# A change to a kernel

A Trainium2 kernel in raw Bass. Each change is traced through the code before it is run; then its result is given, and at the end why.

## The inputs

The reference program's inputs, by name, type and shape:

~~~text
L0_attn_x: float32 [4, 512, 128]
L0_attn_W_state: float32 [128, 128]
L0_attn_b_state: float32 [128]
L0_attn_W_gate: float32 [128, 128]
L0_attn_b_gate: float32 [128]
L0_ffn_ln1_w: float32 [128]
L0_ffn_ln1_b: float32 [128]
L0_ffn_in_proj_w: float32 [384, 128]
L0_ffn_in_proj_b: float32 [384]
L0_ffn_out_proj_w: float32 [128, 128]
L0_ffn_out_proj_b: float32 [128]
L0_ffn_ln2_w: float32 [128]
L0_ffn_ln2_b: float32 [128]
L0_ffn_router_w: float32 [8, 128]
L0_ffn_w1: float32 [8, 128, 256]
L0_ffn_w2: float32 [8, 256, 128]
L1_attn_w_qkv: float32 [128, 3072]
L1_attn_b_qkv: float32 [3072]
L1_attn_w_out: float32 [1024, 128]
L1_attn_b_out: float32 [128]
L1_ffn_Wp1: float32 [128, 128]
L1_ffn_bp1: float32 [128]
L1_ffn_Wp2: float32 [128, 8]
L1_ffn_bp2: float32 [8]
L1_ffn_W1: float32 [8, 128, 256]
L1_ffn_b1: float32 [8, 256]
L1_ffn_W2: float32 [8, 256, 128]
L1_ffn_b2: float32 [8, 128]
L1_ffn_Wo: float32 [128, 128]
L1_ffn_bo: float32 [128]
~~~

## The kernel

This version passes the check below. Parts that the changes do not touch are left out, as marked.

~~~python
from contextlib import ExitStack
import numpy as np
import concourse.bass as bass
from concourse import mybir
ALU = mybir.AluOpType
ACT = mybir.ActivationFunctionType
F32 = mybir.dt.float32
I32 = mybir.dt.int32
X = mybir.AxisListType.X
P = 128
B, T, D = 4, 512, 128
CH = T // P
BD = B * D
H0, HD0 = 16, 8
E = 8
F = 256
FT = F // P
H1, HD1 = 16, 64
PAIRS = H1 // 2
UNIT = 256
UNITS = B * T // UNIT
# ... lines 22 to 29 stand in the diff
ATT_EXP_STEP = 88
ROUTER_EXP_STEP = 198
GATE_TANH_STEP = 160
MOE_STEP = 200
MOE_PERIOD = 9
MOE_LAG = 12
MISC_BANKS = 4
MISC = ([("xnT", 0, 0), ("px", 0, 0)]
        + [(kind, c, 0) for c in range(1, CH) for kind in ("xnT", "px")]
# ... lines 39 to 42 left out
def build(nc, ins, out):
    with ExitStack() as ctx:
        def sb(name, *shape, dt=F32):
            return ctx.enter_context(nc.sbuf_tensor(name, list(shape), dt))
        def sem(name):
            return ctx.enter_context(nc.semaphore(name))
        bank = [ctx.enter_context(nc.psum_tensor(f"bank{i}", [P, 512], F32)) for i in range(8)]
        ident = sb("ident", P, P)
# ... lines 51 to 55 left out
        w1 = sb("w1", P, E * F)
# ... lines 57 to 59 left out
        w_qkv = sb("w_qkv", P, 3, H1 * HD1)
        bqk = sb("bqk", P, 2, PAIRS)
        bq8 = sb("bq8", P, PAIRS)
        bv_row = sb("bv_row", P, H1 * HD1)
        w_out = sb("w_out", P, PAIRS, D)
        own_token = sb("own_token", P, TB)
        w_p1 = sb("w_p1", P, P)
        w_p2 = sb("w_p2", P, E)
        b_p1 = sb("b_p1", P, 1)
        b_p2 = sb("b_p2", 1, E)
        w_o = sb("w_o", P, D)
        rows1 = sb("rows1", P, 2 * D)
        pos = sb("pos", P, UNITS + 1, P)
        falling = sb("falling", P, E)
        exps = sb("exps", P, B)
        def over(tensor, shape, first=0):
            flat = tensor[:]
            while len(flat.shape) > 2:
                flat = flat.rearrange("p a b c -> p a (b c)" if len(flat.shape) == 4 else "p a b -> p (a b)")
            names = "abcd"[:len(shape)]
            flat = flat[:, first:first + int(np.prod(shape))]
            return flat.rearrange(f"p ({' '.join(names)}) -> p {' '.join(names)}", **dict(zip(names, shape)))
        x_tok = sb("x_tok", P, CH, B, D)
# ... lines 83 to 91 left out
        z_tok = sb("z_tok", P, CH, B, D)
        hnT = sb("hnT", P, CH, B, P)
        heads_words = sb("heads_words", P, CH * B * 3 * D + CH * 10 * D)
# ... lines 95 to 99 left out
        sums_words = sb("sums_words", P, 2 * CH * BD)
# ... lines 101 to 107 left out
        x1 = sb("x1", P, CH, B, D)
# ... lines 109 to 114 left out
        gates = sb("gates", P, CH * B, E)
        r16 = sb("r16", P, 8, CH * B)
        xn2_tok = over(xnT, (CH, B, D))
        xn2T = sb("xn2T", P, UNITS + 1, UNIT)
        a1 = sb("a1", P, B)
# ... lines 120 to 132 stand in the diff
        d_late = sem("late_weights_loaded")
        d_exp = sem("chosen_experts_loaded")
        d_out = sem("output_stored")
        ident_zero = sem("ident_zeroed")
        consts = sem("constants_ready")
        vec = sem("vector_step")
# ... lines 139 to 164 left out
        xn2T_done = sem("xn2T_written")
        bc_done = sem("scaled_biases_ready")
        p1_ready = sem("policy_hidden_ready")
        a1_ready = sem("policy_gelu_ready")
# ... lines 169 to 175 left out
        z1_ready = sem("ffn1_sum_ready")
# ... lines 177 to 179 left out
        qT = over(heads_words, (UNIT, H1), CH * B * 3 * D)
        kT = over(sums_words, (UNIT, H1))
        xc = sb("xc", P, UNIT)
        posb = sb("posb", P, PAIRS, P)
        vt = over(xn_tok, (2, H1 * HD1))
# ... lines 185 to 216 stand in the diff
        @block.sync
        def _(sp):
            xs = ins["x"].rearrange("b (c p) d -> p c b d", p=P)
            for c in range(CH):
                sp.dma_start(x_tok[:, c], xs[:, c]).then_inc(d_x[c], 16)
                if c == 0:
# ... lines 223 to 225 left out
                    for dst, name in early:
                        sp.dma_start(dst, ins[name]).then_inc(d_early, 16)
            sp.dma_start(w1[:], ins["w1"]).then_inc(d_moe, 16)
            sp.dma_start(w2[:], ins["w2"]).then_inc(d_moe, 16)
            late = [(w_out[:], "w_out"), (bqk[:], "bqk"), (rows1[:], "rows1"), (w_p1[:], "w_p1"),
                    (w_p2[:], "w_p2"), (b_p1[:], "b_p1"), (b_p2[:], "b_p2"), (w_o[:], "w_o"),
                    (w_qkv[:], "w_qkv"), (pos[:], "pos"), (bv_row[:], "bv_row"), (own_token[:], "own_token")]
            for dst, name in late:
                sp.dma_start(dst, ins[name]).then_inc(d_late, 16)
            sp.wait_ge(hg_ready, FT * CH * E)
            wide = [HD1, UNIT // TB, TB * H1]
# ... lines 237 to 276 stand in the diff
            nc.gpsimd.memset(ident[:], 0.0).then_inc(ident_zero, 1)
            nc.gpsimd.memset(exps[:], -0.5).then_inc(consts, 1)
            gp.wait_ge(ident_zero, 1)
            nc.gpsimd.affine_select(out=ident[:], in_=ident[:], compare_op=ALU.not_equal, fill=1.0, base=0,
                                    pattern=[[-1, P]], channel_multiplier=1).then_inc(consts, 1)
            nc.gpsimd.memset(zero_state[:], 0.0).then_inc(consts, 1)
            for e in range(E):
                nc.gpsimd.memset(falling[:, e:e + 1], float(E - e)).then_inc(consts, 1)
            gp.wait_ge(consts, 3)
            steps = [0]
            def norm(ln, c, src, dst):
                gp.wait_ge(var_ready, ln * CH + c + 1)
                nc.gpsimd.tensor_tensor(rstd[:, ln, c, :], var[:, ln, c, :], exps[:], ALU.pow).then_inc(pool, 1)
                steps[0] += 1
                gp.wait_ge(pool, steps[0])
                for b in range(B):
                    nc.gpsimd.tensor_scalar(dst[:, c, b, :], src[:, c, b, :], mv[:, ln, c, b, 0:1],
                                            rstd[:, ln, c, b:b + 1], ALU.subtract, ALU.mult).then_inc(normed, 1)
# ... lines 295 to 302 left out
            for c in range(CH):
                gp.wait_ge(misc_free, MISC_AT[("qkv", c, B - 1)] + 1)
                n = 0
                for s in range(B):
                    q = qkv[:, c, s:s + 1, 0:D].broadcast_to([P, s + 1, D])
                    ins_ = nc.gpsimd.tensor_tensor(prod[:, c, n:n + s + 1, :], q, qkv[:, c, 0:s + 1, D:2 * D], ALU.mult)
# ... lines 309 to 315 left out
            for c in range(CH):
                gp.wait_ge(prob_ready, c + 1)
                n = 0
                for s in range(B):
                    for u in range(s + 1):
                        prb = sc[:, c, s, u, :].unsqueeze(2).broadcast_to([P, H0, HD0])
                        dst = att[:, c, 0, :] if s == 0 else prod[:, c, n, :]
                        ins_ = nc.gpsimd.tensor_tensor(
# ... lines 324 to 329 left out
            nc.gpsimd.memset(xn2T[:, UNITS, :], 0.0).then_inc(empty_unit, 1)
            for c in range(CH):
                norm(3, c, x_tok, xn2_tok)
                gp.wait_ge(normed, (3 * CH + c + 1) * B)
                if c == 0:
                    gp.wait_ge(bc_done, 1)
                nc.gpsimd.tensor_tensor(
                    xnb2[:, c], xn2_tok[:, c], rows1[:, D:2 * D].unsqueeze(1).broadcast_to([P, B, D]),
                    ALU.add).then_inc(xnb2_ready, 1)
            def positions_of(chunk):
# ... lines 340 to 357 stand in the diff
                n = MISC_AT[use]
                if n >= MISC_BANKS:
                    pe.wait_ge(misc_free, n - MISC_BANKS + 1)
                return misc_bank(use)
            def turn(dst, src):
                for b in range(B):
                    mm = pe.transpose(dst[:, b * P:(b + 1) * P], src[:, b, :], ident[:])
                return mm
# ... lines 366 to 368 left out
            def proj_px(c):
                dst = fill(("px", c, 0))
# ... lines 371 to 389 left out
            def per_token(use, lhs, rhs, n):
                dst = fill(use)
                for b in range(B):
                    mm = pe.matmul(dst[:, b * n:(b + 1) * n], lhs[:, b, :], rhs, start=(b == 0), stop=(b == B - 1),
                                   skip_group_check=True)
# ... lines 395 to 416 left out
            def mix_out(i):
# ... lines 418 to 421 left out
                for f in range(FT):
                    for b in range(B):
                        mm = pe.matmul(bank[5 + i % 2][:, b * D:(b + 1) * D],
# ... lines 425 to 427 left out
            def turn_state(c):
# ... lines 429 to 431 left out
                turn(bank[7], state[:, c]).then_inc(sT_ready, 1)
            def turn_xn2(c):
                pe.wait_ge(normed, B * (3 * CH + c + 1))
                pe.wait_ge(sT_free, c + 1)
                turn(bank[7], xn2_tok[:, c]).then_inc(xn2T_ready, 1)
# ... lines 437 to 445 left out
                    turn_xn2(i // E - 1)
            turn_state(CH - 1)
            turn_xn2(CH - 1)
            pe.wait_ge(xn2T_done, CH)
# ... lines 450 to 537 stand in the diff
                if b >= 2:
                    pe.wait_ge(r_done, b - 1)
                for f in range(FT):
                    mm = pe.matmul(bank[5 + b % 2][:], ew[:, b, F + f * D:F + (f + 1) * D], hg1[:, b, f, :],
                                   start=(f == 0), stop=(f == FT - 1))
                mm.then_inc(r_ready, 1)
# ... lines 544 to 552 stand in the diff
                for c in range(CH):
                    if t == ATT_EXP_STEP + 6 * c:
                        act.wait_ge(sc_ready, c + 1)
                        nc.scalar.activation(sc[:, c].rearrange("p a b h -> p (a b h)"),
                                             sc[:, c].rearrange("p a b h -> p (a b h)"), ACT.Exp,
                                             scale=float(HD0) ** -0.5).then_inc(pe_ready, 1)
                    if t == GATE_TANH_STEP + c:
                        act.wait_ge(misc_free, MISC_AT[("gate", c, 0)] + 1)
                        nc.scalar.activation(tg[:, c], tg[:, c], ACT.Tanh, scale=0.5).then_inc(tg_ready, 1)
                    if t == MOE_STEP + MOE_PERIOD * E * (c + 1) + MOE_LAG:
                        act.wait_ge(z_ready, c + 1)
                        nc.scalar.activation(tz[:, c], x1[:, c], ACT.Tanh, scale=0.5).then_inc(tz_ready, 1)
                if t == ROUTER_EXP_STEP:
                    act.wait_ge(lg_ready, 1)
                    nc.scalar.activation(ex[:], ex[:], ACT.Exp).then_inc(ex_ready, 1)
                i, r = divmod(t - MOE_STEP, MOE_PERIOD)
                if 0 <= i < CH * E and r in (0, 4):
                    n = FT * i + r // 4
# ... lines 571 to 573 left out
                    nc.scalar.activation(hg[:, n % 4, :], bank[1 + n % 4][:], ACT.Gelu).then_inc(hg_ready, 1)
            for t in range(T):
                act.wait_ge(chain_sum, t + 1)
                nc.scalar.activation(state[:, t // P, :, t % P], bank[0][:, 0:B], ACT.Tanh).then_inc(chain_state, 1)
                side(t)
# ... lines 579 to 629 stand in the diff
            def own(ins_):
                count[0] += 1
                ins_.then_inc(vec, 1)
                return count[0]
            def stats_of(ln, c, src, b):
                own(nc.vector.bn_stats(stats[:, ln, c, b, :], src[:, c, b, :]))
            def aggr_of(ln, c, b, done):
                dve.wait_ge(vec, done)
                return own(nc.vector.bn_aggr(mv[:, ln, c, b, :], stats[:, ln, c, b, :]))
            def variance(ln, c, done):
                dve.wait_ge(vec, done)
                nc.vector.tensor_scalar(var[:, ln, c, :], mv[:, ln, c, :, 1], EPS, None, ALU.add).then_inc(var_ready, 1)
# ... lines 642 to 644 left out
            def flat(t):
                return t.rearrange("p b t -> p (b t)")
            def ln_stats(ln, c, src):
# ... lines 648 to 650 left out
                base = count[0] - B
                for b in range(B):
                    last = aggr_of(ln, c, b, base + b + 1)
# ... lines 654 to 697 left out
            def side():
# ... lines 699 to 722 left out
                for c in range(CH):
                    dve.wait_ge(qk_prod, c + 1)
                    n = 0
                    for s in range(B):
                        last = own(nc.vector.tensor_reduce(
# ... lines 728 to 732 left out
                    last = own(nc.vector.tensor_reduce(mx0[:, c], sc[:, c].rearrange("p s u h -> p s h u"), X, ALU.max))
# ... lines 734 to 739 left out
                for c in range(CH):
                    yield from until(ATT_EXP_STEP + 6 * c + 1)
                    dve.wait_ge(pe_ready, c + 1)
                    last = own(nc.vector.tensor_reduce(rs0[:, c], sc[:, c].rearrange("p s u h -> p s h u"), X, ALU.add))
# ... lines 744 to 840 left out
                last = [None] * B
                for i in range(CH * E):
# ... lines 843 to 845 left out
                    for b in range(B):
                        if e:
                            dve.wait_ge(vec, last[b])
                        ins_ = nc.vector.scalar_tensor_tensor(
# ... lines 850 to 869 left out
            for t in range(T):
# ... lines 871 to 879 left out
                nc.vector.tensor_tensor(bank[0][:, 0:B], px[:, t // P, :, t % P], prev, ALU.add).then_inc(chain_sum, 1)
                slot[0] = t
                next(work, None)
            slot[0] = 10 ** 6
            for _ in work:
                pass
# ... lines 886 to 894 stand in the diff
            dve.wait_ge(vec, m)
            m = own(nc.vector.tensor_tensor(eq, lgs, rt[:, 2, :, 0:1].broadcast_to([1, B, E]), ALU.is_equal))
            dve.wait_ge(vec, m)
            m = own(nc.vector.tensor_tensor(eq, eq, falling[0:1, :].unsqueeze(1).broadcast_to([1, B, E]), ALU.mult))
            dve.wait_ge(vec, m)
# ... lines 900 to 958 stand in the diff
                nc.vector.tensor_scalar(rT[:, b, :], bank[5 + b % 2][:], ew[:, b, 2 * F + 2:2 * F + 3], None,
                                        ALU.add).then_inc(r_done, 1)
# ... lines 961 to 977 stand in the diff
    ang = (p * div).astype(np.float32)
    pe = np.zeros((T, HD1), np.float32)
    pe[:, 0::2] = np.sin(ang)
    pe[:, 1::2] = np.cos(ang)
    both = np.concatenate([pe.T, pe.T], 0).reshape(P, CH, P)
    return np.concatenate([both.repeat(2, 1), both[:, :1]], 1)
def block_masks():
    own = np.zeros((HD1, TB, H1), np.float32)
    own[np.arange(TB), np.arange(TB)] = 1.0
# ... lines 987 to 989 left out
def kernel(**inputs):
# ... lines 991 to 993 left out
    def rows(*vs):
# ... lines 995 to 1003 left out
    data = {
# ... lines 1005 to 1016 left out
        "w_out": a["L1_attn_w_out"].reshape(PAIRS, P, D).transpose(1, 0, 2),
        "w_p1": a["L1_ffn_Wp1"], "w_p2": a["L1_ffn_Wp2"], "b_p1": a["L1_ffn_bp1"][:, None],
        "b_p2": a["L1_ffn_bp2"][None, :], "w_o": a["L1_ffn_Wo"],
        "rows1": rows(a["L1_attn_b_out"], a["L1_ffn_bo"]),
        "experts": experts, "pos": positions(),
    }
    nc = bacc.Bacc("TRN2", target_bir_lowering=False, num_devices=1)
    arrays, ins = {}, {}
    for name, v in data.items():
# ... lines 1026 to 1032 stand in the diff
~~~

## The check

Each version is built for the chip and then run in the instruction-level simulator with its race detector on. The run must end, and the outputs must be finite and agree with the reference within bounds. A version can fail by a data race, a semaphore race, a deadlock, NaN or inf, wrong values, a read of memory that it has not written, or a refusal by the build. The simulator fills memory that was never written with NaN and refuses most reads of bytes that still belong to an earlier tile.

## Change 1, to the kernel above

~~~diff
--- before.py
+++ after.py
@@ -22,8 +22,7 @@
 TB = P // H1
 KB = UNIT // TB
 MB = KB // 4
-PROJ = 12
-PR_USES = PROJ + 2
+OB = MB // 2
 EPS = 1e-5
 NEG = -3.0e38
 MASKED = -1.0e30
@@ -120,13 +119,12 @@
         rt = sb("rt", 1, 6, B, E)
         sel = sb("sel", 1, B, dt=I32)
         ew = sb("ew", P, B, 2 * F + 3)
-        hg1 = over(sums_words, (B, FT, T))
-        rT = over(z_tok, (B, T))
+        hg1 = over(heads_words, (B, FT, T))
+        rT = over(heads_words, (B, T), B * FT * T)
         xnb2 = over(px, (CH, B, D))
-        z1 = over(w1, (CH, B, D))
+        z1 = over(x1, (CH, B, D))
         tz1 = over(state, (CH, B, D))
         s_all = over(hnT, (CH, B, D))
-        y_all = over(s_all, (CH, B, D))
         d_x = [sem(f"x_loaded{c}") for c in range(CH)]
         d_early = sem("early_weights_loaded")
         d_moe = sem("moe_weights_loaded")
@@ -185,32 +183,47 @@
         vb = over(w2, (KB, HD1))
         sc1 = over(heads_words, (KB, H1), CH * B * 3 * D + UNIT * H1)
         m1 = over(heads_words, (3, KB), CH * B * 3 * D + UNIT * H1 + KB * H1)
-        pex = over(w1, (2, 4, P)).rearrange("p r k (t g) -> p r k t g", t=TB)
-        ptT = over(w1, (2, 4, P), 8 * P)
+        pex = over(w1, (4, 4, P)).rearrange("p r k (t g) -> p r k t g", t=TB)
+        ptT = over(heads_words, (2, 4, P))
         onT = over(z_tok, (UNIT, PAIRS))
         v_dram = nc.dram_tensor("v_by_token", (2, P, H1 * HD1), F32, kind="Internal").ap()
         S, TR, O, PR = bank[0:2], bank[2:4], [bank[4], bank[7]], bank[5:7]
+        FB = [bank[2], bank[3], bank[4], bank[7]]
         empty_unit = sem("empty_unit_ready")
         masks_in = sem("masks_loaded")
         xc_ready = sem("unit_staged")
         posb_ready = sem("positions_ready")
-        pr_ready = sem("projection_ready")
-        pr_free = sem("projection_read")
+        q_ready = sem("q_projected")
+        q_free = sem("q_copied")
+        k_ready = sem("k_projected")
+        k_free = sem("k_copied")
+        v_ready = sem("v_projected")
+        v_free = sem("v_copied")
         v_out = sem("v_stored")
         v_in = sem("v_by_block_loaded")
         vb_free = sem("v_by_block_used")
+        v_made = sem("v_of_next_unit_made")
         score = sem("scores_ready")
         sc_max = sem("block_scores_ready")
         sc_sub = sem("unit_scores_centred")
         sc_exp = sem("unit_exp_ready")
         prob = sem("unit_probs_ready")
         small = sem("softmax_step")
-        spread = sem("probs_spread")
+        spread_v = sem("vector_spread_probs")
+        spread_p = sem("gpsimd_spread_probs")
         turned = sem("probs_turned")
         tcopy = sem("turned_probs_copied")
         pvd = sem("pv_ready")
-        ocopy = sem("pv_copied")
-        y_done = sem("chunk_output_ready")
+        even_copied = sem("values_of_even_blocks_copied")
+        odd_copied = sem("values_of_odd_blocks_copied")
+        s_ready = sem("attention_output_ready")
+        s_free = sem("attention_output_read")
+        gated = sem("output_step")
+        y_done = sem("unit_output_ready")
+        def copy_of(n, half, h):
+            src = O[n % 2][half * HD1:(half + 1) * HD1, :].rearrange("p (k t q h) -> p k t q h", k=4, t=TB, h=2)
+            dst = onT[h * HD1:(h + 1) * HD1, n * 64:(n + 1) * 64, :].rearrange("p (k j t) q -> p k j (t q)", k=4, j=2)
+            return dst[:, :, half, :], src[:, :, :, :, h].rearrange("p k t q -> p k (t q)")
         block = ctx.enter_context(nc.Block())
         def misc_bank(use):
             return bank[1 + MISC_AT[use] % MISC_BANKS]
@@ -237,40 +250,47 @@
             for dst, name in ((qT, "mask_q"), (kT, "mask_k")):
                 sp.dma_start(dst[HD1:P].rearrange("p (k t) h -> p k (t h)", t=TB),
                              ins[name].unsqueeze(1).broadcast_to(wide)).then_inc(masks_in, 16)
+            sp.wait_ge(empty_unit, 1)
+            sp.wait_ge(xn2T_done, 1)
+            sp.dma_start(xc[:], xn2T[:, 0, :]).then_inc(xc_ready, 16)
+            def v_store():
+                sp.dma_start(v_dram.rearrange("b p n -> p b n"), vt[:]).then_inc(v_out, 16)
+            def v_load():
+                sp.dma_start(vb[:], v_dram.rearrange("b (k t) (g d) -> (t g) (b k) d", t=TB, d=HD1)
+                             ).then_inc(v_in, 16)
+            def y_store(u):
+                sp.dma_start(out[bass.ds(u, 1), :, :, :].rearrange("u b p d -> p (u b) d"),
+                             s_all[:].rearrange("p c b d -> p (c b) d")[:, bass.ds(2 * u, 2), :]).then_inc(d_out, 16)
+            sp.wait_ge(v_free, 4)
+            v_store()
+            sp.wait_ge(v_ready, 4)
             sp.wait_ge(xn2T_done, CH)
-            sp.dma_start(xc[:], xn2T[:, 0, :]).then_inc(xc_ready, 16)
+            sp.dma_start(xc[:], xn2T[:, 1, :]).then_inc(xc_ready, 16)
             sp.wait_ge(sel_ready, 1)
             for b in range(B):
                 e = sp.value_load(sel[0:1, b:b + 1], min_val=0, max_val=E - 1)
                 sp.dma_start(ew[:, b, :], ins["experts"][bass.ds(e, 1), :, :].rearrange("e p n -> (e p) n")
                              ).then_inc(d_exp, 16)
-            def v_store():
-                sp.dma_start(v_dram.rearrange("b p n -> p b n"), vt[:]).then_inc(v_out, 16)
-            def v_load():
-                sp.dma_start(vb[:], v_dram.rearrange("b (k t) (g d) -> (t g) (b k) d", t=TB, d=HD1)
-                             ).then_inc(v_in, 16)
-            sp.wait_ge(pr_free, 12)
-            v_store()
             sp.wait_ge(v_out, 16)
             v_load()
-            sp.wait_ge(empty_unit, 1)
-            with sp.Fori(0, UNITS) as u:
-                sp.wait_ge(pr_ready, u * PR_USES + 12)
-                sp.dma_start(xc[:], xn2T[:, bass.ds(u + 1, 1), :].rearrange("p a t -> p (a t)")
-                             ).then_inc(xc_ready, 16)
-                sp.wait_ge(pr_free, u * PR_USES + 24)
+            with sp.Fori(0, UNITS - 1) as u:
+                sp.wait_ge(v_free, 4 * u + 8)
+                sp.sem_inc(v_made, 1)
                 sp.wait_ge(v_in, u * 16 + 16)
                 v_store()
+                sp.dma_start(xc[:], xn2T[:, bass.ds(u + 2, 1), :].rearrange("p a t -> p (a t)")
+                             ).then_inc(xc_ready, 16)
                 sp.wait_ge(v_out, u * 16 + 32)
-                sp.wait_ge(pvd, u * MB + MB + 1)
+                sp.wait_ge(pvd, u * MB + MB + 2)
                 sp.sem_inc(vb_free, 1)
                 v_load()
-            sp.wait_ge(v_in, 16 * (UNITS + 1))
-            ys = out.rearrange("b (c p) d -> p c b d", p=P)
-            for c in range(CH):
-                sp.wait_ge(y_done, c + 1)
-                sp.dma_start(ys[:, c], y_all[:, c]).then_inc(d_out, 16)
-            sp.wait_ge(d_out, 16 * CH)
+                sp.wait_ge(y_done, u + 1)
+                y_store(u)
+            sp.wait_ge(v_in, 16 * UNITS)
+            sp.wait_ge(xc_ready, 16 * (UNITS + 1))
+            sp.wait_ge(y_done, UNITS)
+            y_store(UNITS - 1)
+            sp.wait_ge(d_out, 16 * UNITS)
         N_EARLY, N_MOE, N_LATE = 7 * 16, 2 * 16, 12 * 16
         @block.gpsimd
         def _(gp):
@@ -340,18 +360,26 @@
                 nc.gpsimd.tensor_tensor(posb[:], chunk.broadcast_to([P, PAIRS, P]),
                                         bqk[:, 1, :].unsqueeze(2).broadcast_to([P, PAIRS, P]),
                                         ALU.add).then_inc(posb_ready, 1)
+            def spread_pool(u, m):
+                gp.wait_ge(turned, u * MB + m + 1)
+                nc.gpsimd.tensor_tensor(
+                    pex[:, m % 4], sc1[:, 4 * m:4 * m + 4, :].unsqueeze(2).broadcast_to([P, 4, TB, H1]),
+                    own_token[:].unsqueeze(1).unsqueeze(3).broadcast_to([P, 4, TB, H1]), ALU.mult).then_inc(spread_p, 1)
             gp.wait_ge(d_late, N_LATE)
             positions_of(pos[:, 0:1, :])
-            gp.sem_inc(spread, 1)
-            with gp.Fori(0, UNITS) as u:
-                gp.wait_ge(pr_free, u * PR_USES + 8)
-                positions_of(pos[:, bass.ds(u + 1, 1), :])
+            gp.wait_ge(k_free, 4)
+            positions_of(pos[:, 1:2, :])
+            with gp.Fori(0, UNITS - 1) as u:
                 gp.wait_ge(prob, u + 1)
-                for m in range(MB):
-                    gp.wait_ge(turned, u * MB + max(m, 1))
-                    nc.gpsimd.tensor_tensor(
-                        pex[:, m % 2], sc1[:, 4 * m:4 * m + 4, :].unsqueeze(2).broadcast_to([P, 4, TB, H1]),
-                        own_token[:].unsqueeze(1).unsqueeze(3).broadcast_to([P, 4, TB, H1]), ALU.mult).then_inc(spread, 1)
+                spread_pool(u, 1)
+                spread_pool(u, 3)
+                gp.wait_ge(k_free, 4 * u + 8)
+                positions_of(pos[:, bass.ds(u + 2, 1), :])
+                spread_pool(u, 5)
+                spread_pool(u, 7)
+            gp.wait_ge(prob, UNITS)
+            for m in range(1, MB, 2):
+                spread_pool(UNITS - 1, m)
         @block.tensor
         def _(pe):
             def fill(use):
@@ -450,88 +478,91 @@
             pe.wait_ge(y_free, CH * E)
             pe.wait_ge(d_late, N_LATE)
             xn2T_cb = xn2T[:, 0:UNITS, :].rearrange("p u t -> p (u t)").rearrange("p (c b t) -> p c b t", c=CH, b=B)
-            pe.matmul(bank[5][:, 0:B], w_p1[:], xn2T_cb[:, CH - 1, :, P - 1], start=True, stop=True).then_inc(p1_ready, 1)
+            pe.matmul(bank[7][:, 0:B], w_p1[:], xn2T_cb[:, CH - 1, :, P - 1], start=True, stop=True).then_inc(p1_ready, 1)
+            def project(u, first=False):
+                pe.wait_ge(xc_ready, u * 16 + 16)
+                for quad in range(4):
+                    for part, (ready, free) in enumerate(((q_ready, q_free), (k_ready, k_free))):
+                        if quad:
+                            pe.wait_ge(free, 4 * u + quad)
+                        elif not first:
+                            pe.wait_ge(s_free, 2 * (u - 1) + part + 1)
+                        for j in range(2):
+                            col = (2 * quad + j) * P
+                            mm = pe.matmul(PR[part][:, j * UNIT:(j + 1) * UNIT], w_qkv[:, part, col:col + P], xc[:],
+                                           start=(j == 0), stop=(j == 1), skip_group_check=True)
+                        mm.then_inc(ready, 1)
+                for n in range(4):
+                    b, half = divmod(n, 2)
+                    if n < 2:
+                        pe.wait_ge((q_free, k_free)[n], 4 * u + 4)
+                    else:
+                        pe.wait_ge(v_free, 4 * u + n - 1)
+                    pe.matmul(PR[half][:], xc[:, b * P:(b + 1) * P], w_qkv[:, 2, half * 512:(half + 1) * 512],
+                              start=True, stop=True).then_inc(v_ready, 1)
+            def scores(u, m, first=False):
+                if not first or m >= 2:
+                    pe.wait_ge(sc_max, u * MB + m - 1)
+                for i in range(4):
+                    cols = slice((4 * m + i) * TB, (4 * m + i + 1) * TB)
+                    mm = pe.matmul(S[m % 2][:, i * P:(i + 1) * P], qT[:, cols, :].rearrange("p t h -> p (t h)"),
+                                   kT[:, cols, :].rearrange("p t h -> p (t h)"),
+                                   start=(i == 0), stop=(i == 3), skip_group_check=True)
+                mm.then_inc(score, 1)
+            def turn_probs(u, m):
+                pe.wait_ge((spread_v, spread_p)[m % 2], u * (MB // 2) + m // 2 + 1)
+                pe.wait_ge(tcopy, u * MB + m + 1)
+                for i in range(4):
+                    mm = pe.transpose(TR[m % 2][:, i * P:(i + 1) * P],
+                                      pex[:, m % 4, i].rearrange("p t g -> p (t g)"), ident[:])
+                mm.then_inc(turned, 1)
+            def values(u):
+                turn_probs(u, 0)
+                for m in range(MB):
+                    if m + 1 < MB:
+                        turn_probs(u, m + 1)
+                    if m == 0:
+                        pe.wait_ge(v_in, u * 16 + 16)
+                    pe.wait_ge(tcopy, u * MB + m + 3)
+                    if m % 2 == 0:
+                        pe.wait_ge(even_copied, u * OB + m // 2 + 1)
+                        pe.wait_ge(odd_copied, u * OB + m // 2 + 1)
+                    for i in range(4):
+                        half, col = i % 2, 2 * (m % 2) + i // 2
+                        mm = pe.matmul(O[m // 2 % 2][half * HD1:(half + 1) * HD1, col * P:(col + 1) * P],
+                                       vb[:, 4 * m + i, :], ptT[:, m % 2, i], start=(col == 0), stop=(col == 3),
+                                       skip_group_check=True)
+                    mm.then_inc(pvd, 1)
+            def attention_out(u, b, last=False):
+                pe.wait_ge(even_copied, u * OB + 2 * b + 4)
+                pe.wait_ge(odd_copied, u * OB + 2 * b + 4)
+                if last:
+                    pe.wait_ge(s_free, 2 * u + b + 1)
+                else:
+                    pe.wait_ge(v_free, 4 * u + 7 + b)
+                for p in range(PAIRS):
+                    mm = pe.matmul(PR[b][:, 0:D], onT[:, b * P:(b + 1) * P, p], w_out[:, p, :],
+                                   start=(p == 0), stop=(p == PAIRS - 1))
+                mm.then_inc(s_ready, 1)
+            project(0, first=True)
             pe.wait_ge(a1_ready, 1)
             for b in range(B):
-                mm = pe.matmul(bank[6][0:1, b * E:(b + 1) * E], a1[:, b:b + 1], w_p2[:],
+                mm = pe.matmul(bank[4][0:1, b * E:(b + 1) * E], a1[:, b:b + 1], w_p2[:],
                                start=(b == 0), stop=(b == B - 1), skip_group_check=True)
             mm.then_inc(p2_ready, 1)
-            def project(count, before):
-                for n in range(12):
-                    if n >= 2 or before:
-                        pe.wait_ge(pr_free, count(n - 1))
-                    dst = PR[n % 2]
-                    if n < 8:
-                        part, quad = divmod(n, 4)
-                        for j in range(2):
-                            first = (2 * quad + j) * P
-                            mm = pe.matmul(dst[:, j * UNIT:(j + 1) * UNIT], w_qkv[:, part, first:first + P], xc[:],
-                                           start=(j == 0), stop=(j == 1), skip_group_check=True)
-                    else:
-                        b, half = divmod(n - 8, 2)
-                        mm = pe.matmul(dst[:], xc[:, b * P:(b + 1) * P], w_qkv[:, 2, half * 512:(half + 1) * 512],
-                                       start=True, stop=True)
-                    mm.then_inc(pr_ready, 1)
-            pe.wait_ge(xc_ready, 16)
+            pe.wait_ge(masks_in, 32)
+            pe.wait_ge(k_free, 4)
+            for m in range(MB):
+                scores(0, m, first=True)
             pe.wait_ge(sel_ready, 1)
-            project(lambda n: n, 0)
-            pe.wait_ge(masks_in, 32)
-            pe.sem_inc(turned, 1)
-            pe.sem_inc(pvd, 1)
-            with pe.Fori(0, UNITS) as u:
-                base = u * PR_USES
-                pe.wait_ge(pr_free, base + 8)
-                for m in range(MB):
-                    pe.wait_ge(sc_max, u * MB + max(m, 1))
-                    for i in range(4):
-                        cols = slice((4 * m + i) * TB, (4 * m + i + 1) * TB)
-                        mm = pe.matmul(S[m % 2][:, i * P:(i + 1) * P], qT[:, cols, :].rearrange("p t h -> p (t h)"),
-                                       kT[:, cols, :].rearrange("p t h -> p (t h)"),
-                                       start=(i == 0), stop=(i == 3), skip_group_check=True)
-                    mm.then_inc(score, 1)
-                pe.wait_ge(xc_ready, u * 16 + 32)
-                project(lambda n: base + PROJ + n, 1)
-                def turn_probs(m):
-                    pe.wait_ge(spread, u * MB + m + 2)
-                    pe.wait_ge(tcopy, u * MB + max(m, 1))
-                    for i in range(4):
-                        mm = pe.transpose(TR[m % 2][:, i * P:(i + 1) * P],
-                                          pex[:, m % 2, i].rearrange("p t g -> p (t g)"), ident[:])
-                    mm.then_inc(turned, 1)
-                turn_probs(0)
-                for m in range(MB):
-                    if m + 1 < MB:
-                        turn_probs(m + 1)
-                    if m == 0:
-                        pe.wait_ge(v_in, u * 16 + 16)
-                    pe.wait_ge(tcopy, u * MB + m + 2)
-                    if m % 2 == 0:
-                        pe.wait_ge(ocopy, u * (MB // 2) + max(m // 2, 1))
-                    for i in range(4):
-                        k = 4 * m + i
-                        for h in range(2):
-                            mm = pe.matmul(O[m // 2 % 2][h * HD1:(h + 1) * HD1, (k % 8) * 64:(k % 8 + 1) * 64],
-                                           vb[:, k, :], ptT[:, m % 2, i, h:P:2], start=(k % 8 == 0), stop=(k % 8 == 7),
-                                           skip_group_check=True)
-                    mm.then_inc(pvd, 1)
-                    if m in (5, MB - 1):
-                        b = m // 6
-                        pe.wait_ge(ocopy, u * (MB // 2) + 2 * b + 3)
-                        pe.wait_ge(pr_free, base + 2 * PROJ - 1 + b)
-                        for p in range(PAIRS):
-                            mm = pe.matmul(PR[b][:, 0:D], onT[:, b * P:(b + 1) * P, p], w_out[:, p, :],
-                                           start=(p == 0), stop=(p == PAIRS - 1))
-                        mm.then_inc(pr_ready, 1)
+            pe.wait_ge(v_free, 4)
             for b in range(B):
                 pe.wait_ge(d_exp, 16 * B)
-                if b == 0:
-                    pe.wait_ge(pr_free, UNITS * PR_USES + PROJ)
-                    pe.wait_ge(ocopy, UNITS * MB // 2 + 1)
                 for f in range(FT):
                     n = b * FT + f
                     if n >= 4:
                         pe.wait_ge(f_gelu, n - 3)
-                    pe.matmul(bank[1 + n % 4][:], ew[:, b, f * P:(f + 1) * P], xn2T_cb[:, :, b, :],
+                    pe.matmul(FB[n % 4][:], ew[:, b, f * P:(f + 1) * P], xn2T_cb[:, :, b, :],
                               start=True, stop=True).then_inc(f_ready, 1)
             for b in range(B):
                 pe.wait_ge(f_gelu, FT * (b + 1))
@@ -544,9 +575,24 @@
             for b in range(B):
                 pe.wait_ge(r_done, b + 1)
                 for t in range(CH):
-                    mm = pe.matmul(bank[1 + b][:, t * D:(t + 1) * D], rT[:, b, t * P:(t + 1) * P], w_o[:],
+                    mm = pe.matmul(FB[b][:, t * D:(t + 1) * D], rT[:, b, t * P:(t + 1) * P], w_o[:],
                                    start=(t == 0), stop=(t == CH - 1), skip_group_check=True)
                 mm.then_inc(o_ready, 1)
+            pe.wait_ge(z1_ready, B)
+            pe.sem_inc(turned, 4)
+            pe.sem_inc(pvd, 2)
+            pe.sem_inc(s_ready, 2)
+            with pe.Fori(0, UNITS - 1) as u:
+                project(u + 1)
+                values(u)
+                attention_out(u, 0)
+                for m in range(MB):
+                    scores(u + 1, m)
+                    if m == 1:
+                        attention_out(u, 1)
+            values(UNITS - 1)
+            for b in range(2):
+                attention_out(UNITS - 1, b, last=True)
         @block.scalar
         def _(act):
             def side(t):
@@ -579,51 +625,56 @@
             for t in range(T, MOE_STEP + MOE_PERIOD * E * CH + MOE_LAG + 1):
                 side(t)
             act.wait_ge(p1_ready, 1)
-            nc.scalar.activation(a1[:], bank[5][:, 0:B], ACT.Gelu, bias=b_p1[:]).then_inc(a1_ready, 1)
-            def q_copy(quad, src):
-                for j in range(2):
-                    for h in range(2):
-                        pair = 2 * quad + j
-                        rows = slice(h * HD1, (h + 1) * HD1)
-                        q = nc.scalar.activation(qT[0:HD1, :, 2 * pair + h], src[rows, j * UNIT:(j + 1) * UNIT],
-                                                 ACT.Identity, bias=bq8[rows, pair:pair + 1], scale=float(HD1) ** -0.5)
-                q.then_inc(pr_free, 1)
-            def o_copy(u, n):
-                act.wait_ge(pvd, u * MB + 2 * n + 3)
-                if n == 0:
-                    act.wait_ge(pr_ready, u * PR_USES + PROJ)
-                nc.scalar.copy(onT[:, n * 64:(n + 1) * 64, :].rearrange("p t h -> p (t h)"), O[n % 2][:]).then_inc(ocopy, 1)
-            act.wait_ge(bc_done, 2)
-            act.sem_inc(tcopy, 1)
-            act.sem_inc(ocopy, 1)
-            for quad in range(4):
-                act.wait_ge(pr_ready, quad + 1)
-                q_copy(quad, PR[quad % 2])
-            with act.Fori(0, UNITS) as u:
-                base = u * PR_USES + PROJ
-                act.wait_ge(sc_sub, u + 1)
-                nc.scalar.activation(sc1[:], sc1[:], ACT.Exp).then_inc(sc_exp, 1)
+            nc.scalar.activation(a1[:], bank[7][:, 0:B], ACT.Gelu, bias=b_p1[:]).then_inc(a1_ready, 1)
+            def q_copy(u):
                 for quad in range(4):
-                    act.wait_ge(pr_ready, base + quad + 1)
-                    act.wait_ge(pr_free, base + quad)
-                    q_copy(quad, PR[quad % 2])
+                    act.wait_ge(q_ready, 4 * u + quad + 1)
+                    for j in range(2):
+                        for h in range(2):
+                            pair = 2 * quad + j
+                            rows = slice(h * HD1, (h + 1) * HD1)
+                            q = nc.scalar.activation(qT[0:HD1, :, 2 * pair + h], PR[0][rows, j * UNIT:(j + 1) * UNIT],
+                                                     ACT.Identity, bias=bq8[rows, pair:pair + 1],
+                                                     scale=float(HD1) ** -0.5)
+                    q.then_inc(q_free, 1)
+            def even_copy(u, n):
+                act.wait_ge(pvd, u * MB + 2 * n + 4)
+                if n % 2 == 0:
+                    act.wait_ge(s_ready, 2 * u + n // 2 + 1)
+                for h in range(2):
+                    dst, src = copy_of(n, 0, h)
+                    o = nc.scalar.copy(dst, src)
+                o.then_inc(even_copied, 1)
+            def values(u):
                 for m in range(MB):
-                    act.wait_ge(turned, u * MB + m + 2)
-                    act.wait_ge(pvd, u * MB + max(m, 1))
+                    act.wait_ge(turned, u * MB + m + 5)
+                    act.wait_ge(pvd, u * MB + m + 1)
                     nc.scalar.copy(ptT[:, m % 2].rearrange("p k c -> p (k c)"), TR[m % 2][:]).then_inc(tcopy, 1)
                     if m >= 2 and m % 2 == 0:
-                        o_copy(u, m // 2 - 1)
-                o_copy(u, MB // 2 - 1)
+                        even_copy(u, m // 2 - 1)
+                even_copy(u, OB - 1)
+            act.wait_ge(bc_done, 2)
+            q_copy(0)
             act.wait_ge(d_exp, 16 * B)
             for b in range(B):
                 for f in range(FT):
                     n = b * FT + f
                     act.wait_ge(f_ready, n + 1)
-                    nc.scalar.activation(hg1[:, b, f, :], bank[1 + n % 4][:], ACT.Gelu,
+                    nc.scalar.activation(hg1[:, b, f, :], FB[n % 4][:], ACT.Gelu,
                                          bias=ew[:, b, 2 * F + f:2 * F + f + 1]).then_inc(f_gelu, 1)
             act.wait_ge(z1_ready, B)
             for c in range(CH):
                 nc.scalar.activation(tz1[:, c], z1[:, c], ACT.Tanh, scale=0.5).then_inc(tz1_ready, 1)
+            act.sem_inc(tcopy, 2)
+            act.sem_inc(even_copied, 2)
+            with act.Fori(0, UNITS - 1) as u:
+                act.wait_ge(sc_sub, u + 1)
+                nc.scalar.activation(sc1[:], sc1[:], ACT.Exp).then_inc(sc_exp, 1)
+                q_copy(u + 1)
+                values(u)
+            act.wait_ge(sc_sub, UNITS)
+            nc.scalar.activation(sc1[:], sc1[:], ACT.Exp).then_inc(sc_exp, 1)
+            values(UNITS - 1)
         @block.vector
         def _(dve):
             count = [0]
@@ -886,9 +937,78 @@
             for _ in prep(CH - 1):
                 pass
             evac_xn2T(CH - 1)
+            def k_copy(u, quad):
+                dve.wait_ge(k_ready, 4 * u + quad + 1)
+                if quad == 0:
+                    dve.wait_ge(posb_ready, u + 1)
+                for h in range(2):
+                    rows = slice(h * HD1, (h + 1) * HD1)
+                    pairs = slice(2 * quad, 2 * quad + 2)
+                    for b in range(2):
+                        k = nc.vector.tensor_tensor(
+                            kT[0:HD1, b * P:(b + 1) * P, 4 * quad + h:4 * quad + h + 3:2].rearrange("p t j -> p j t"),
+                            PR[1][rows, :].rearrange("p (j b t) -> p j b t", j=2, b=2)[:, :, b, :],
+                            posb[rows, pairs, :], ALU.add)
+                k.then_inc(k_free, 1)
+            def v_copy(u, n):
+                b, half = divmod(n, 2)
+                cols = slice(half * 512, (half + 1) * 512)
+                dve.wait_ge(v_ready, 4 * u + n + 1)
+                nc.vector.tensor_tensor(vt[:, b, cols], PR[half][:], bv_row[:, cols], ALU.add).then_inc(v_free, 1)
+            def per_block(t):
+                return t.unsqueeze(2).broadcast_to([P, KB, H1])
+            def block_scores(u, m):
+                dve.wait_ge(score, u * MB + m + 1)
+                nc.vector.tensor_reduce(sc1[:, 4 * m:4 * m + 4, :],
+                                        S[m % 2][:].rearrange("p (k t g) -> p k g t", k=4, t=TB), X, ALU.max
+                                        ).then_inc(sc_max, 1)
+            def centre(u):
+                dve.wait_ge(sc_max, u * MB + MB)
+                nc.vector.tensor_reduce(m1[:, 0], sc1[:], X, ALU.max).then_inc(small, 1)
+                dve.wait_ge(small, u * 3 + 1)
+                nc.vector.tensor_tensor(sc1[:], sc1[:], per_block(m1[:, 0]), ALU.subtract).then_inc(sc_sub, 1)
+            def probs(u):
+                dve.wait_ge(sc_exp, u + 1)
+                nc.vector.tensor_reduce(m1[:, 1], sc1[:], X, ALU.add).then_inc(small, 1)
+                dve.wait_ge(small, u * 3 + 2)
+                nc.vector.reciprocal(m1[:, 2], m1[:, 1]).then_inc(small, 1)
+                dve.wait_ge(small, u * 3 + 3)
+                nc.vector.tensor_tensor(sc1[:], sc1[:], per_block(m1[:, 2]), ALU.mult).then_inc(prob, 1)
+            def spread_vector(u, m):
+                if m == 0:
+                    dve.wait_ge(prob, u + 1)
+                dve.wait_ge(turned, u * MB + m + 1)
+                nc.vector.tensor_tensor(
+                    pex[:, m % 4], sc1[:, 4 * m:4 * m + 4, :].unsqueeze(2).broadcast_to([P, 4, TB, H1]),
+                    own_token[:].unsqueeze(1).unsqueeze(3).broadcast_to([P, 4, TB, H1]), ALU.mult).then_inc(spread_v, 1)
+            def odd_copy(u, n):
+                dve.wait_ge(pvd, u * MB + 2 * n + 4)
+                if n % 2 == 0:
+                    dve.wait_ge(s_ready, 2 * u + n // 2 + 1)
+                for h in range(2):
+                    dst, src = copy_of(n, 1, h)
+                    o = nc.vector.tensor_copy(dst, src)
+                o.then_inc(odd_copied, 1)
+            def tile_of(t, n):
+                return t[:].rearrange("p c b d -> p (c b) d")[:, bass.ds(n, 1), :].rearrange("p a d -> p (a d)")
+            def output(u, b):
+                dve.wait_ge(s_ready, 2 * u + b + 3)
+                s = tile_of(s_all, 2 * u + b)
+                nc.vector.tensor_tensor(s, PR[b][:, 0:D], rows1[:, 0:D], ALU.add).then_inc(s_free, 1)
+                dve.wait_ge(s_free, 2 * u + b + 3)
+                nc.vector.scalar_tensor_tensor(out=s, in0=s, scalar=0.5, in1=tile_of(z1, 2 * u + b),
+                                               op0=ALU.mult, op1=ALU.mult).then_inc(gated, 1)
+                dve.wait_ge(gated, 2 * u + b + 1)
+                y = nc.vector.tensor_tensor(s, s, tile_of(x_tok, 2 * u + b), ALU.add)
+                if b:
+                    y.then_inc(y_done, 1)
+            for quad in range(4):
+                k_copy(0, quad)
+            for n in range(4):
+                v_copy(0, n)
             dve.wait_ge(p2_ready, 1)
             lgs, eq = rt[:, 0], rt[:, 1]
-            m = own(nc.vector.tensor_tensor(lgs, bank[6][0:1, 0:B * E].rearrange("p (b e) -> p b e", b=B),
+            m = own(nc.vector.tensor_tensor(lgs, bank[4][0:1, 0:B * E].rearrange("p (b e) -> p b e", b=B),
                                             b_p2[:].unsqueeze(1).broadcast_to([1, B, E]), ALU.add))
             dve.wait_ge(vec, m)
             m = own(nc.vector.tensor_reduce(rt[:, 2, :, 0], lgs, X, ALU.max))
@@ -900,59 +1020,9 @@
             m = own(nc.vector.tensor_reduce(rt[:, 3, :, 0], eq, X, ALU.max))
             dve.wait_ge(vec, m)
             nc.vector.tensor_scalar(sel[:], rt[:, 3, :, 0], -1.0, float(E), ALU.mult, ALU.add).then_inc(sel_ready, 1)
-            def k_copy(quad, src):
-                for h in range(2):
-                    rows = slice(h * HD1, (h + 1) * HD1)
-                    pairs = slice(2 * quad, 2 * quad + 2)
-                    for b in range(2):
-                        k = nc.vector.tensor_tensor(
-                            kT[0:HD1, b * P:(b + 1) * P, 4 * quad + h:4 * quad + h + 3:2].rearrange("p t j -> p j t"),
-                            src[rows, :].rearrange("p (j b t) -> p j b t", j=2, b=2)[:, :, b, :],
-                            posb[rows, pairs, :], ALU.add)
-                k.then_inc(pr_free, 1)
-            def v_copy(n, src):
-                b, half = divmod(n, 2)
-                cols = slice(half * 512, (half + 1) * 512)
-                nc.vector.tensor_tensor(vt[:, b, cols], src[:], bv_row[:, cols], ALU.add).then_inc(pr_free, 1)
-            dve.sem_inc(sc_max, 1)
-            dve.wait_ge(posb_ready, 1)
-            for n in range(4, 12):
-                dve.wait_ge(pr_ready, n + 1)
-                dve.wait_ge(pr_free, n)
-                k_copy(n - 4, PR[n % 2]) if n < 8 else v_copy(n - 8, PR[n % 2])
-            def per_block(t):
-                return t.unsqueeze(2).broadcast_to([P, KB, H1])
-            with dve.Fori(0, UNITS) as u:
-                base = u * PR_USES + PROJ
-                for m in range(MB):
-                    dve.wait_ge(score, u * MB + m + 1)
-                    if m == 0:
-                        dve.wait_ge(spread, u * MB + 1)
-                    nc.vector.tensor_reduce(sc1[:, 4 * m:4 * m + 4, :],
-                                            S[m % 2][:].rearrange("p (k t g) -> p k g t", k=4, t=TB), X, ALU.max
-                                            ).then_inc(sc_max, 1)
-                dve.wait_ge(sc_max, u * MB + MB + 1)
-                nc.vector.tensor_reduce(m1[:, 0], sc1[:], X, ALU.max).then_inc(small, 1)
-                dve.wait_ge(small, u * 3 + 1)
-                nc.vector.tensor_tensor(sc1[:], sc1[:], per_block(m1[:, 0]), ALU.subtract).then_inc(sc_sub, 1)
-                dve.wait_ge(sc_exp, u + 1)
-                nc.vector.tensor_reduce(m1[:, 1], sc1[:], X, ALU.add).then_inc(small, 1)
-                dve.wait_ge(small, u * 3 + 2)
-                nc.vector.reciprocal(m1[:, 2], m1[:, 1]).then_inc(small, 1)
-                dve.wait_ge(small, u * 3 + 3)
-                nc.vector.tensor_tensor(sc1[:], sc1[:], per_block(m1[:, 2]), ALU.mult).then_inc(prob, 1)
-                dve.wait_ge(posb_ready, u + 2)
-                for n in range(4, 12):
-                    dve.wait_ge(pr_ready, base + n + 1)
-                    dve.wait_ge(pr_free, base + n)
-                    if n == 8:
-                        dve.wait_ge(v_out, u * 16 + 16)
-                    k_copy(n - 4, PR[n % 2]) if n < 8 else v_copy(n - 8, PR[n % 2])
-                for b in range(2):
-                    dve.wait_ge(pr_ready, base + 12 + b + 1)
-                    s_tile = s_all[:].rearrange("p c b d -> p (c b) d")[:, bass.ds(2 * u + b, 1), :]
-                    nc.vector.tensor_tensor(s_tile.rearrange("p a d -> p (a d)"), PR[b][:, 0:D], rows1[:, 0:D],
-                                            ALU.add).then_inc(pr_free, 1)
+            for m in range(MB):
+                block_scores(0, m)
+            centre(0)
             dve.wait_ge(d_exp, 16 * B)
             for b in range(B):
                 dve.wait_ge(r_ready, b + 1)
@@ -961,17 +1031,49 @@
             dve.wait_ge(xnb2_ready, CH)
             for b in range(B):
                 dve.wait_ge(o_ready, b + 1)
-                nc.vector.scalar_tensor_tensor(out=z1[:, :, b, :], in0=bank[1 + b][:].rearrange("p (c d) -> p c d", c=CH),
+                nc.vector.scalar_tensor_tensor(out=z1[:, :, b, :], in0=FB[b][:].rearrange("p (c d) -> p c d", c=CH),
                                                scalar=0.3, in1=xnb2[:, :, b, :], op0=ALU.mult, op1=ALU.add).then_inc(z1_ready, 1)
             for c in range(CH):
                 dve.wait_ge(tz1_ready, c + 1)
                 m = own(nc.vector.scalar_tensor_tensor(out=flat(z1[:, c]), in0=flat(tz1[:, c]), scalar=1.0, in1=flat(z1[:, c]),
                                                        op0=ALU.add, op1=ALU.mult))
-                dve.wait_ge(vec, m)
-                m = own(nc.vector.scalar_tensor_tensor(out=flat(z1[:, c]), in0=flat(z1[:, c]), scalar=0.5, in1=flat(s_all[:, c]),
-                                                       op0=ALU.mult, op1=ALU.mult))
-                dve.wait_ge(vec, m)
-                nc.vector.tensor_tensor(flat(y_all[:, c]), flat(z1[:, c]), flat(x_tok[:, c]), ALU.add).then_inc(y_done, 1)
+            dve.wait_ge(vec, m)
+            dve.sem_inc(s_free, 2)
+            dve.sem_inc(odd_copied, 2)
+            def unit(u, last=False):
+                probs(u)
+                spread_vector(u, 0)
+                if last:
+                    spread_vector(u, 2)
+                else:
+                    for quad in range(4):
+                        k_copy(u + 1, quad)
+                        if quad == 1:
+                            spread_vector(u, 2)
+                    for n in range(4):
+                        if n == 0:
+                            dve.wait_ge(v_out, u * 16 + 16)
+                        v_copy(u + 1, n)
+                spread_vector(u, 4)
+                odd_copy(u, 0)
+                spread_vector(u, 6)
+                for n in range(1, OB):
+                    odd_copy(u, n)
+                output(u, 0)
+                if last:
+                    output(u, 1)
+                    return
+                for m in range(MB):
+                    if m == 0:
+                        dve.wait_ge(spread_v, u * (MB // 2) + MB // 2)
+                        dve.wait_ge(spread_p, u * (MB // 2) + MB // 2)
+                    block_scores(u + 1, m)
+                    if m == 1:
+                        output(u, 1)
+                centre(u + 1)
+            with dve.Fori(0, UNITS - 1) as u:
+                unit(u)
+            unit(UNITS - 1, last=True)
 def positions():
     p = np.arange(T, dtype=np.float32)[:, None]
     div = np.exp(np.arange(0, HD1, 2, dtype=np.float32) * np.float32(-(np.log(10000.0) / HD1))).astype(np.float32)
@@ -1026,7 +1128,7 @@
         v = np.ascontiguousarray(v)
         arrays[f"in_{name}"] = v
         ins[name] = nc.dram_tensor(f"in_{name}", v.shape, mybir.dt.from_np(v.dtype), kind="ExternalInput").ap()
-    out = nc.dram_tensor("out_x", (B, T, D), F32, kind="ExternalOutput").ap()
+    out = nc.dram_tensor("out_x", (UNITS, 2, P, D), F32, kind="ExternalOutput").ap()
     build(nc, ins, out)
     r = run_bass_kernel_spmd(nc, [arrays], core_ids=[0])
-    return r.results[0]["out_x"]
+    return r.results[0]["out_x"].reshape(CH, B, P, D).transpose(1, 0, 2, 3).reshape(B, T, D)
~~~

### Trace

1. The diff, hunk by hunk.
- Constants: `PROJ`, `PR_USES` go; `OB = MB // 2`. TB=8, UNITS=8, KB=32, MB=8, OB=4.
- Aliases: `hg1`, `rT`, `ptT` move into `heads_words`, `z1` into `x1`; `pex` becomes four slots in `w1`; `y_all` goes.
- Semaphores: `pr_*` split into `q_`, `k_`, `v_`; `spread` and `ocopy` split by engine; `s_ready`, `s_free`, `gated`, `v_made` are new; `FB` = banks 2, 3, 4, 7; `copy_of` is new.
- SP: `xc` prefetched two units ahead, loop of 7 trips, output stored per unit.
- GpSimd: odd spreads. PE: loop body is project(u+1), values(u), output, scores(u+1). ACT: even copies. DVE: even spreads, odd copies, gating per unit.
- Host: `out_x` is (8, 2, 128, 128), transposed back.

2. Aliases. `heads_words` has 6144 + 5120 = 11264 words. `hg1` takes 0..4095, `rT` 4096..6143, `qT` 6144..10239, `sc1` to 10751, `m1` to 10847. So the mask rows and the early `qT`/`sc1` are untouched by the FFN. `kT` keeps `sums_words`, which `hg1` has left. `ptT` (0..1023) overlaps `hg1`: its first ACT write waits `turned` ≥ 5, and PE gives the initial 4 only after `pe.wait_ge(z1_ready, B)`, hence after every `hg1` matmul. `pex` is 4·4·128 = 2048 words, exactly E·F of `w1`, and is also held back by `turned`. The last reads of `x1` and `hnT` lie in omitted lines; the printed tanh of `x1` precedes in ACT's queue the `a1` and FFN work that z1 follows.

3. Prologue banks. The `p1` matmul moves to bank 7, last holding turns; `pe.wait_ge(xn2T_done, CH)` stands before it. PE waits `a1_ready` before bank 4 gets the router logits, and `sel_ready` before the FFN uses banks 4 and 7. DVE reads the logits before `sel_ready`. Banks 5/6 for `r_ready` follow `v_free` ≥ 4. The second use of `FB` in the `w_o` matmuls follows `f_gelu` ≥ 8 for all b. These close.

4. Prologue deadlock? PE project(0) needs `q_free` (ACT, after `a1`, whose matmul is already issued) and `k_free`, `v_free` (DVE). DVE then waits `p2_ready`, which PE issues after project(0). PE scores(0, 2) waits `sc_max` ≥ 1, which DVE gives after `sel_ready`; PE waits `sel_ready` only after all eight scores. SP waits `v_free` 4, stores, then loads xc unit 1 and the experts. No cycle.

5. `xc`. Unit 0 is chunk 0, b 0..1, so `xn2T_done` ≥ 1 covers it. Unit 1 loads after `v_ready` ≥ 4, the last read of unit 0. Trip u loads unit u+2 after `v_free` ≥ 4u+8, the end of unit u+1. u=6 loads index 8, the empty unit (UNITS+1 = 9 rows). Nine loads give 144 = 16·(UNITS+1). Each increment follows PE's wait for the previous one, so two loads cannot fill one count.

6. Projection banks. project(1) waits `s_free` ≥ 1 and 2, met by `dve.sem_inc(s_free, 2)`; project(2) waits 3 and 4, exactly output(0,0) and output(0,1). V uses n=0, 1 wait all four q and k copies; n=2, 3 wait `v_free` 4u+1 and 4u+2. attention_out(u,b) waits `v_free` 4u+7+b: for b=0 the third v copy (PR[0]), for b=1 the fourth. The last unit waits `s_free` 15 and 16; 2+14 = 16 exist. `posb` is rewritten after `k_free` 4u+8, and index u+2 ends at 8 of 9.

7. Probability ring. Spread m waits `turned` u·8+m+1. With offset 4, u=1, m=0 needs 9, the fifth real turn, block 4 of unit 0, which held slot 0. Middle: u=1, m=5 needs 14, the tenth real turn, unit 1 block 1, slot 1. PE waits `spread_v`/`spread_p` at u·4+m//2+1; each engine makes four per unit. `TR`: m=2 waits `tcopy` 3, the first real copy with offset 2. The matmul waits m+3, its own copy; m=7 waits 10 = 8+2. `ptT` reuse waits `pvd` m+1, real m−1, block m−2. Correct.

8. Are the four-column groups right? `col = 2*(m%2)+i//2`, `half = i%2`, so block in the bank = 2·col+half. `copy_of` writes `dst[:, :, half, :]` with (k j t), the same 2k+half. Columns split (k t q h), 4·8·8·2 = 512, and row block h of `onT` receives head 2q+h, matching `w_out`'s pair-by-(head, d) layout. The merges hold: source t step 16 = 8·2, destination token step 8. Each half starts at col 0; later columns find cleared bits and overwrite, as the Trainium skill's page on PSUM states per bank and quadrant.

9. ACT and DVE now read one O bank together: `even_copy` partitions 0–63, `odd_copy` 64–127. Is that a collision? The Trainium skill's PSUM page says different quadrants of one bank run clean, and these halves share none. PE reuses the bank only after `even_copied` and `odd_copied` u·4+m//2+1: m=4 needs 3, offset 2 plus copy 0; u=1, m=0 needs 5, copy 2 of unit 0, same bank. Copies wait `pvd` u·8+2n+4, real 2n+2. For `onT`, n=0 and n=2 wait `s_ready` 2u+1 and 2u+2, real outputs of unit u−1 for b=0 and 1.

10. Loop deadlock, u=0 as the pattern. DVE: spreads 0 and 2, k and v copies, spread 4 (`turned` 5, real 1), odd copy 0, spread 6 (`turned` 7, real 3). PE: matmul 1 needs turn 2, thus spread 2, already given; turn 4 needs spread 4; matmul 4 needs copy 0 from both engines. ACT gives its copy in its m=2 step, after matmul 1; PE gets there without that copy. Turn 6 comes in PE's m=5 and spread 6 precedes odd copy 1. GpSimd waits `k_free` 8 before spread 5; k copies do not depend on it. Free of cycles.

11. `sc1`/`qT`/`kT` reuse. `block_scores(u+1, 0)` follows `spread_v` and `spread_p` at 4u+4. `k_copy(u+1)` follows a `k_ready` from a matmul issued after scores(u); the TensorE page says matmuls complete in program order. S[0] for u+1 waits `sc_max` 8u+7, block 6. `small` gains three per unit, matching u·3+1..3.

12. V path and output. `v_store` of unit u+1 waits `v_in` u·16+16; `v_copy(u+1)` waits `v_out` u·16+16; `v_load` waits `pvd` u·8+10, all eight blocks. Loads total 8, as the final wait asks. `output` waits `s_ready` 2u+b+3, then `s_free` 2u+b+3 and `gated` 2u+b+1 between dependent operations. `y_done` comes on the b=1 write, the later one in DVE's strict FIFO. SP's `y_done` u+1 is reached within DVE's unit(u), so it blocks no later store. The arithmetic is x + 0.5·s·z1(1+tanh), unchanged. Tile 2u+b = 4c+b, so reshape (CH, B, P, D) and the transpose restore (B, T, D).

13. Operands. GpSimd touches no PSUM; the DVE spread has both SBUF inputs at partition 0; DVE outputs with `z1`, `x_tok` and `s` start at 0. `sem_inc` by 2 or 4 and SP's two dynamic sides in `y_store` are new uses of forms already present; nothing printed forbids them. `v_made` is incremented and never waited on, which is harmless.

14. Weighing: no fault was found. The riskiest new access is the shared read of an O bank by ACT and DVE, closed by the disjoint halves in `copy_of` and by PE's paired `even_copied`/`odd_copied` waits. Remaining doubt lies in omitted lines for the `x1` and `heads_words` users and in the builder's view of the new dynamic operands. A pass is forecast.

Verdict before the run: it passes the check (chance of passing: 80 in 100).

### Result

The version passed the check.

## Why change 1 passed

A near version failed with a data race:

~~~text
PsumBankConflict: PSUM bank conflict (core 0): DVE READ(bank4) and the earlier Activation READ(bank4) both use PSUM bank 4, partitions 0-31, and nothing orders them: the earlier instruction is Activation instruction #639 and engine DVE is only synchronized with Activation instructions through #637.
Prior Instruction I-3072 : ACT TensorCopy wait:S[attention_output_ready]>=R[Activation_tmp_3069] out=[dt.float32@z_tok_set:[[2048, 64], [128, 4], [1, 64]]] in=[dt.float32@bank4_set:[[512, 64], [2, 256]]] 
[cut]
~~~

From that version to this one:

~~~diff
--- before.py
+++ after.py
@@ -215,6 +215,6 @@
         tcopy = sem("turned_probs_copied")
         pvd = sem("pv_ready")
-        even_copied = sem("values_of_even_heads_copied")
-        odd_copied = sem("values_of_odd_heads_copied")
+        even_copied = sem("values_of_even_blocks_copied")
+        odd_copied = sem("values_of_odd_blocks_copied")
         s_ready = sem("attention_output_ready")
         s_free = sem("attention_output_read")
@@ -642,6 +642,6 @@
                 if n % 2 == 0:
                     act.wait_ge(s_ready, 2 * u + n // 2 + 1)
-                for half in range(2):
-                    dst, src = copy_of(n, half, 0)
+                for h in range(2):
+                    dst, src = copy_of(n, 0, h)
                     o = nc.scalar.copy(dst, src)
                 o.then_inc(even_copied, 1)
@@ -986,6 +986,6 @@
                 if n % 2 == 0:
                     dve.wait_ge(s_ready, 2 * u + n // 2 + 1)
-                for half in range(2):
-                    dst, src = copy_of(n, half, 1)
+                for h in range(2):
+                    dst, src = copy_of(n, 1, h)
                     o = nc.vector.tensor_copy(dst, src)
                 o.then_inc(odd_copied, 1)
~~~

The easiest place to break was the shared evacuation of a values bank by ACT and DVE. `even_copy` and `odd_copy` both wait for `pvd` at `u * MB + 2 * n + 4`, and at even `n` also for `s_ready`, both counted by PE; nothing orders one against the other, so they can read `O[n % 2]` at once.

In `copy_of` the `half` argument picks the partitions, `O[n % 2][half * HD1:(half + 1) * HD1, :]`, while `h`, in the bank, picks only every second column. The passing code calls `copy_of(n, 0, h)` on ACT, partitions 0–63, and `copy_of(n, 1, h)` on DVE, partitions 64–127, so no quadrant is shared.

The near version looped over `half` on both engines and fixed `h` at 0 on ACT and 1 on DVE. Each then read all 128 partitions in alternate columns. The message names that pair: DVE and Activation reads of bank 4, partitions 0–31, unordered, the ACT input being `[[512, 64], [2, 256]]`, 64 partitions at column step 2.

The deciding rule is the PSUM page's: two engines collide per bank and 32-partition quadrant, read against read and disjoint columns included, while different quadrants run clean. The message agrees. PE stays out through its waits on `even_copied` and `odd_copied`.

The trace in hindsight. The forecast was right. Step 9 decided it: it asked about ACT and DVE reading one O bank together and closed it on partitions 0–63 against 64–127, the very split the near version lacked. Recounted and agreeing: the offsets of 4 on `turned` and 2 on `tcopy`, `pvd`, `even_copied`, `odd_copied`, `s_ready` and `s_free`; nine `xc` loads, 144; the 11264 words of `heads_words`.

Step 2's last readers of `x1` and `hnT` rest on left-out lines, and step 13 closes the `sem_inc` and dynamic forms on nothing forbidding them. The pass settles both doubts for the checker; a chip was not run.

To carry over. When the evacuation of one PSUM bank is split between ACT and DVE with no wait between them, check that the split is by whole 32-partition quadrants; a split by columns still collides, even when both only read.
